# A change to a kernel

A Trainium2 kernel in raw Bass. Each change is traced through the code before it is run; then its result is given, and at the end why.

## The inputs

From the reference program:

~~~python
kernel_name = 'mk_decoder_preln_d1_seqx_r8_1fa57f'
~~~

The reference program's inputs, by name, type and shape:

~~~text
x: float32 [8, 128, 512]
ctx_4096: float32 [8, 128, 512]
mask_BxSxS2_bk0: bool [8, 128, 128]
L0_attn_freqs_cos: float32 [1, 64]
L0_attn_freqs_sin: float32 [1, 64]
L0_attn_wq: float32 [4096, 512]
L0_attn_wk: float32 [1024, 512]
L0_attn_wv: float32 [1024, 512]
L0_attn_wo: float32 [512, 4096]
L0_attn_k_cache: float32 [128, 32, 8, 128]
L0_attn_v_cache: float32 [128, 32, 8, 128]
L0_attn_block_idx: int32 [16]
L0_xattn_position_bias: float32 [32, 128, 128]
L0_xattn_ln_weight: float32 [512]
L0_xattn_w_q: float32 [4096, 512]
L0_xattn_w_k: float32 [4096, 512]
L0_xattn_w_v: float32 [4096, 512]
L0_xattn_w_out: float32 [512, 4096]
L0_ffn_W1: float32 [512, 2048]
L0_ffn_b1: float32 [2048]
L0_ffn_W2: float32 [2048, 512]
L0_ffn_b2: float32 [512]
~~~

## The kernel

This version passes the check below. Parts that the changes do not touch are left out, as marked.

~~~python
from contextlib import ExitStack
import concourse.bass as bass
from concourse import mybir
F32 = mybir.dt.float32
F32R = mybir.dt.float32r
U8 = mybir.dt.uint8
I32 = mybir.dt.int32
ALU = mybir.AluOpType
ACT = mybir.ActivationFunctionType
AX_X = mybir.AxisListType.X
P = 128
B, D = 8, 512
C = D // P
TOK = B * P
HALF = TOK // 2
NH, NKV = 32, 8
REP = NH // NKV
TOPK, BLOCK, NBLK = 16, 32, 128
T = TOPK * BLOCK + P
KT = T // P
KB = T // BLOCK
TH = T // 2
FF = 4 * D
NF = FF // P
UNITS = 2 * NH
FUNITS = 2 * NF
SCALE = float(P) ** -0.5
EPS = 1e-5
NEG = -1e30
def decoder_layer(nc, x, ctxT, mask, fcos, fsin, wq, wk, wv, wo, kc, vc, bidx,
                  xbias, lnw, xwq, xwk, xwv, xwo, w1, b1, w2, b2, out):
    with ExitStack() as ctx:
        def sb(stack, name, shape, dt=F32):
            return stack.enter_context(nc.sbuf_tensor(name, shape, dt))
        def pair(stack, name, shape):
            return sb(stack, name + "_hi", shape, F32R), sb(stack, name + "_lo", shape, F32R)
        def sem(name):
            return ctx.enter_context(nc.semaphore(name))
        xacc = sb(ctx, "xacc", [P, B, D])
# ... lines 40 to 43 left out
        nrm = sb(ctx, "nrm", [P, 10, B])
# ... lines 45 to 85 left out
            mask_sb = sb(ph, "mask_sb", [P, B, P], U8)
# ... lines 87 to 90 left out
            anykey = sb(ph, "anykey", [P, B])
# ... lines 92 to 116 left out
        bank = ctx.enter_context(nc.psum_tensor("bank", [P, 8, 512], F32))
# ... lines 118 to 123 left out
        L = {}
# ... lines 125 to 136 left out
        s_ctx, s_mask, s_lnw = [sem(f"ctx_in{i}") for i in range(2)], sem("mask_in"), sem("lnw_in")
# ... lines 138 to 149 left out
        f = {n: sem("f_" + n) for n in (
            "w1hi", "w1lo", "w2hi", "w2lo", "h", "gelu", "hhi", "hlo", "y", "acc", "sum", "finite", "fin")}
        s_out = sem("out_written")
        S_bank = [bank[:, 2 * i:2 * i + 2, 0:TH] for i in range(2)]
        T_bank = [bank[:, 4 + i, :] for i in range(2)]
        O_bank, M_bank = bank[:, 6, :], bank[:, 7, :]
        XS_bank = bank[:, 0:2, :].rearrange("p b (t n) -> p (b t) n", t=2)
        XO_bank = bank[:, 2:4, :].rearrange("p b (t n) -> p (b t) n", t=2)
        XT_bank, XQ_bank, XK_bank, XV_bank = (bank[:, i, :] for i in (2, 4, 5, 6))
        XW_bank = [bank[:, i, :] for i in (7, 7, 7, 4)]
        H_bank = [bank[:, i, :] for i in range(2)]
        Y_bank = [bank[:, 2 + i, :] for i in range(4)]
        def ln_bank(p, b):
            return b if p == 3 else b % 4
        LAST1 = 4 * UNITS
        block = ctx.enter_context(nc.Block())
        @block.sync
        def _(sp):
            sp.dma_start(rope[:, 0, 0:64], fcos.partition_broadcast(P)).then_inc(s_rope_in, 16)
            sp.dma_start(rope[:, 1, 0:64], fsin.partition_broadcast(P)).then_inc(s_rope_in, 16)
            sp.dma_start(idx_sb[:, :], bidx).then_inc(s_idx_in, 16)
            for b in range(4):
                sp.dma_start(xacc[:, b, :], x[b]).then_inc(s_x[b], 16)
            for h in range(2):
                sp.dma_start(wq_raw[:, h], wq[h]).then_inc(s_wqraw[h], 16)
            for b in range(4, B):
                sp.dma_start(xacc[:, b, :], x[b]).then_inc(s_x[b], 16)
            kv_src = [wk[0], wk[1], wv[0], wv[1]]
            sp.dma_start(kv_raw[:, 0], kv_src[0]).then_inc(s_kvraw[0], 16)
# ... lines 179 to 224 left out
            sp.dma_start(xwq_raw[:, 0], xwq[0]).then_inc(s_xraw["q"][0], 16)
            sp.dma_start(mask_sb[:, :, :], mask).then_inc(s_mask, 16)
            sp.dma_start(lnw_sb[:, :], lnw.partition_broadcast(P)).then_inc(s_lnw, 16)
            for h in range(2):
                sp.dma_start(bias_sb[:, h], xbias[h]).then_inc(s_xraw["bias"][h], 16)
            sp.dma_start(xwk_raw[:, 1], xwk[1]).then_inc(s_xraw["k"][1], 16)
            sp.dma_start(xwq_raw[:, 1], xwq[1]).then_inc(s_xraw["q"][1], 16)
# ... lines 232 to 237 left out
            def c_load(it, u):
# ... lines 239 to 242 left out
                if not static or h + 2 < NH:
# ... lines 244 to 250 left out
                    sp.dma_start(bias_sb[:, hp], xbias[bass.ds(h + 2, 1)].rearrange("a p n -> (a p) n"))\
                      .then_inc(s_xraw["bias"][hp], 16)
                if u % 4 == 2 and (not static or h // 2 + 2 < NH // 2):
                    pr = it + u // 4
# ... lines 255 to 262 left out
            for u in range(1, 8):
                c_load(14, u)
            sp.wait_ge(c["k"], UNITS)
            sp.dma_start(b2_sb[:, :], b2.partition_broadcast(P)).then_inc(s_b, 16)
            for h in range(2):
# ... lines 268 to 300 left out
            def link(ins):
                chain[0] += 1
                ins.then_inc(s_pool, 1)
                pool.wait_ge(s_pool, chain[0])
# ... lines 305 to 321 left out
            def split_wq(h, hp, loads, first=False):
                rotate(None if first else h, hp, loads).then_inc(a_rot1, 1)
                pool.wait_ge(a_rot1, h + 1)
                g.tensor_tensor(wq_rot[:, :, :], wq_cos[:, :, :], wq_sin[:, :, :], ALU.add).then_inc(a["rot"], 1)
                pool.wait_ge(a["wqhi"], h + 1)
                pool.wait_ge(a["rot"], h + 1)
                g.tensor_tensor(wq_lo[:, hp], wq_rot[:, :, :], wq_hi[:, hp], ALU.subtract).then_inc(a["wqlo"], 1)
            def split_lo(dst, raw, hi, hi_sem, h, lo_sem):
                pool.wait_ge(hi_sem, h + 1)
                g.tensor_tensor(dst, raw, hi, ALU.subtract).then_inc(lo_sem, 1)
# ... lines 332 to 335 left out
            def a_step(it, u):
                h, hp = it * 4 + u // 2, (u // 2) % 2
                if u % 2 == 0 and (not isinstance(h, int) or h + 2 < NH):
                    split_wq(h + 2, hp, (it * 2 + u // 4 + 2) * 16)
                if u % 2 == 1 and (not isinstance(h, int) or h + 1 < NH):
                    split_lo(wo_lo[:, 1 - hp], wo_raw[:, 1 - hp], wo_hi[:, 1 - hp], a["wohi"], h + 1, a["wolo"])
                if isinstance(h, int) and UNITS - 6 <= it * 8 + u < UNITS - 2:
                    ch = it * 8 + u - (UNITS - 6)
                    split_lo(cT_lo[:, ch, :], c_raw[:, ch % 2, :], cT_hi[:, ch, :], s_chi, ch, s_clo)
# ... lines 345 to 356 left out
            def bias_mask(n, half, hp, loads):
                pool.wait_ge(s_xraw["bias"][hp], loads)
                g.tensor_tensor(comb[:, half], bias_sb[:, hp].unsqueeze(1).to_broadcast([P, 4, P]),
                                negmask[:, 4 * half:4 * half + 4, :], ALU.add).then_inc(c["comb"], 1)
# ... lines 361 to 365 left out
            def c_step(it, u):
                n = it * 4 + u
                h, hp = it * 2 + u // 2, (u // 2) % 2
                static = isinstance(h, int)
                if not static or n + 2 < UNITS:
                    pool.wait_ge(c["score"], n + 1)
                    bias_mask(n + 2, u % 2, 1 - hp, (it + (u // 2 + 1) // 2 + 1) * 16)
                if u % 2 == 0 and (not static or h + 2 < NH):
                    split_lo(xwq_lo[:, hp], xwq_raw[:, hp], xwq_hi[:, hp], c["qwhi"], h + 2, c["qwlo"])
                    split_lo(xwk_lo[:, hp], xwk_raw[:, hp], xwk_hi[:, hp], c["kwhi"], h + 2, c["kwlo"])
                if u % 2 == 1 and (not static or h + 1 < NH):
                    split_lo(xwo_lo[:, 1 - hp], xwo_raw[:, 1 - hp], xwo_hi[:, 1 - hp], c["owhi"], h + 1, c["owlo"])
                if u % 4 == 1 and (not static or it + u // 4 + 1 < NH // 2):
                    split_lo(xwv_lo[:, :, :], xwv_raw[:, :, :], xwv_hi[:, :, :], c["vwhi"], it + u // 4 + 1, c["vwlo"])
# ... lines 380 to 394 left out
            def f_step(it, u):
                h, hp = it * 2 + u // 2, (u // 2) % 2
                static = isinstance(h, int)
                if u % 2 == 0 and (not static or h + 2 < NF):
                    split_lo(w1_lo[:, hp], w1_raw[:, hp], w1_hi[:, hp], f["w1hi"], h + 2, f["w1lo"])
                if u % 2 == 1 and (not static or h + 1 < NF):
                    split_lo(w2_lo[:, 1 - hp], w2_raw[:, 1 - hp], w2_hi[:, 1 - hp], f["w2hi"], h + 1, f["w2lo"])
# ... lines 402 to 413 left out
        def _(act):
            s = nc.scalar
            def copy(dst, src):
                return s.activation(dst, src, ACT.Copy)
            def ln_sqrt(p, cnt):
                tiles = slice(4 * ((cnt - 1) // (2 if p == 2 else 1)), 4 * ((cnt - 1) // (2 if p == 2 else 1)) + 4)
                act.wait_ge(L[p, "stat"], cnt)
                s.activation(nrm[:, 1, tiles], nrm[:, 0, tiles], ACT.Sqrt).then_inc(L[p, "sqrt"], 1)
            def ln_hi(p, half):
                for b in range(4 * half, 4 * half + 4):
                    act.wait_ge(L[p, "tr"], b + 1)
                    copy(xT_hi[:, :, b * P:(b + 1) * P],
                         bank[:, ln_bank(p, b), :].rearrange("p (c n) -> p c n", c=C)).then_inc(L[p, "hi"], 1)
            def kv_split(m):
                act.wait_ge(s_kvraw[m % 2], 16 * (m // 2 + 1))
                if m >= 2:
                    act.wait_ge(s_kvmm, m - 1)
                copy(kv_stage[m % 2][0][:, :, :], kv_raw[:, m % 2]).then_inc(s_kvhi, 1)
            def kv_evac(m):
                if m < 2:
                    act.wait_ge(s_ktr, m + 1)
                    for g_ in range(4):
                        last = copy(K_all[:, TOPK:KB, 4 * m + g_, :],
                                    bank[:, 6, g_ * P:(g_ + 1) * P].rearrange("p (b t) -> p b t", t=BLOCK))
                else:
                    act.wait_ge(s_kvmm, m + 1)
                    last = copy(V_all[:, KT - 1, (m - 2) * D:(m - 1) * D], bank[:, 4 + m % 2, :])
                last.then_inc(s_kvev, 1)
            def wq_split(h, hp):
                act.wait_ge(a["rot"], h + 1)
                copy(wq_hi[:, hp], wq_rot[:, :, :]).then_inc(a["wqhi"], 1)
            def raw_split(hi, raw, in_sem, loads, out_sem):
                act.wait_ge(in_sem, loads)
                copy(hi, raw).then_inc(out_sem, 1)
            def kv_group(grp, slot):
                act.wait_ge(s_kcache, 16 * TOPK)
                act.wait_ge(s_vcache, 16 * TOPK)
                copy(K_hi[:, slot].rearrange("p (b t) -> p b t", t=BLOCK), K_all[:, :, grp, :]).then_inc(a["Khi"], 1)
                copy(V_hi[:, slot], V_all[:, :, bass.ds(grp * P, P)] if not isinstance(grp, int)
                     else V_all[:, :, grp * P:(grp + 1) * P]).then_inc(a["Vhi"], 1)
            def exps(n, slot, i):
                act.wait_ge(a["max"], 4 * n + i + 1)
                s.activation(prob[:, slot, i, :].rearrange("p (a t) -> p a t", a=2), S_bank[i % 2], ACT.Exp,
                             bias=negmax[:, slot, i:i + 1], scale=1.0,
                             accum_out=rowsum[:, slot, i:i + 1]).then_inc(a["exp"], 1)
            def q_evac(n, k, cnt):
                act.wait_ge(a["q"], cnt)
                copy(q_hi[:, k], M_bank).then_inc(a["qhi"], 1)
# ... lines 462 to 481 left out
            def a_step(it, u):
# ... lines 483 to 489 left out
                for j in range(KT):
# ... lines 491 to 501 left out
                    act.wait_ge(a["tr"], KT * n + j + 1)
                    copy(pT_hi[:, j, :], T_bank[j % 2 if k == 0 else (j + 1) % 2]).then_inc(a["pThi"], 1)
                    if 0 < j < 4 and more1:
                        exps(n + 1, 1 - k, j)
# ... lines 506 to 520 left out
            for u in range(1, 8):
                a_step(7, u)
            act.wait_ge(a["pv"], UNITS)
            copy(oT_hi[:, :], O_bank).then_inc(a["oThi"], 1)
            def k_evac(n, k, cnt):
                act.wait_ge(c["k"], cnt)
                copy(xk[:, k, :, 0, :], XK_bank.rearrange("p (t n) -> p t n", t=4)).then_inc(c["khi"], 1)
            def xq_evac(n, k, cnt):
                act.wait_ge(c["q"], cnt)
                copy(xq_hi[:, k], XQ_bank).then_inc(c["qhi"], 1)
            def c_exps(n, slot):
                for i in range(4):
                    act.wait_ge(c["max"], n + 1)
                    s.activation(xprob[:, slot, i, :], xscore[:, slot, i, :], ACT.Exp,
                                 bias=negmax[:, slot, i:i + 1], scale=1.0,
                                 accum_out=rowsum[:, slot, i:i + 1]).then_inc(c["exp"], 1)
            def v_evac(half, j, cnt):
                act.wait_ge(c["v"], cnt)
                copy(xV_hi[:, half, 2 * j:2 * j + 2, :],
                     XV_bank.rearrange("p (t n) -> p t n", t=2)).then_inc(c["vhi"], 1)
            v_evac(0, 0, 1)
            ln_sqrt(2, 1)
            ln_sqrt(2, 2)
            v_evac(0, 1, 2)
            k_evac(0, 0, 1)
            ln_hi(2, 0)
            ln_sqrt(2, 3)
            ln_sqrt(2, 4)
            xq_evac(0, 0, 1)
            v_evac(1, 0, 3)
            k_evac(1, 1, 2)
            ln_hi(2, 1)
            v_evac(1, 1, 4)
            xq_evac(1, 1, 2)
            raw_split(xwo_hi[:, 0], xwo_raw[:, 0], s_xraw["o"][0], 16, c["owhi"])
            for b in range(B):
                act.wait_ge(L[2, "lo"], B)
                s.activation(xacc[:, b, :], xacc[:, b, :], ACT.Identity, bias=nrm[:, 9, b:b + 1],
                             scale=nrm[:, 8, b:b + 1]).then_inc(c["res"], 1)
            c_exps(0, 0)
            def c_step(it, u):
                n, k = it * 4 + u, u % 2
                h, hp = it * 2 + u // 2, (u // 2) % 2
                static = isinstance(n, int)
                more1, more2 = (not static or n + 1 < UNITS), (not static or n + 2 < UNITS)
                act.wait_ge(c["tr"], n + 1)
                copy(xpT[:, :, 0, :], XT_bank.rearrange("p (t n) -> p t n", t=4)).then_inc(c["pThi"], 1)
                vs = (u % 4 == 0 and not (static and n == 0)) or (u % 4 == 3 and more1)
                if vs:
                    vhalf = 1 if u % 4 == 0 else 0
                    cnt = (it + u // 4) * 4 + (2 if vhalf else 4)
                    v_evac(vhalf, 0, cnt + 1)
                if more1:
                    c_exps(n + 1, 1 - k)
                if more2:
                    act.wait_ge(c["q"], n + 3)
                    copy(xq_hi[:, k], XQ_bank).then_inc(c["qhi"], 1)
                if vs:
                    v_evac(vhalf, 1, cnt + 2)
                act.wait_ge(c["pv"], n + 1)
                copy(xo[:, 0], XO_bank[:, :, 0:P]).then_inc(c["ohi"], 1)
                act.wait_ge(c["osum"], n + 1)
                copy(xoT_hi[:, k].rearrange("p (t n) -> p t n", t=4), xo[:, 1]).then_inc(c["oThi"], 1)
                if more2:
                    k_evac(n + 2, k, n + 3)
                if k == 0 and (not static or h + 2 < NH):
                    loads = (it + u // 4 + 2) * 16
                    raw_split(xwq_hi[:, hp], xwq_raw[:, hp], s_xraw["q"][hp], loads, c["qwhi"])
                    raw_split(xwk_hi[:, hp], xwk_raw[:, hp], s_xraw["k"][hp], loads, c["kwhi"])
                if k == 1 and (not static or h + 1 < NH):
                    raw_split(xwo_hi[:, 1 - hp], xwo_raw[:, 1 - hp], s_xraw["o"][1 - hp],
                              (it + (u // 2 + 1) // 2 + 1) * 16, c["owhi"])
                if u % 4 == 1 and (not static or it + u // 4 + 1 < NH // 2):
                    raw_split(xwv_hi[:, :, :], xwv_raw[:, :, :], s_xvraw, (it + u // 4 + 2) * 16, c["vwhi"])
                if static and n == UNITS - 2:
                    for h_ in range(2):
                        raw_split(w1_hi[:, h_], w1_raw[:, h_], s_w1raw[h_], 16, f["w1hi"])
                    raw_split(w2_hi[:, 0], w2_raw[:, 0], s_w2raw[0], 16, f["w2hi"])
            c_step(0, 0)
            with act.Fori(0, 14) as it:
                for u in range(1, 5):
                    c_step(it, u)
            for u in range(1, 8):
                c_step(14, u)
            ln_sqrt(3, 1)
            ln_hi(3, 0)
            ln_sqrt(3, 2)
            def gelu(n, k, hp, loads):
                act.wait_ge(s_b1[hp], loads)
                act.wait_ge(f["h"], n + 1)
                s.activation(hid[:, k], H_bank[k], ACT.Gelu_apprx_tanh, bias=b1_sb[:, hp:hp + 1],
                             scale=1.0).then_inc(f["gelu"], 1)
                act.wait_ge(f["gelu"], n + 1)
                copy(hid_hi[:, k], hid[:, k]).then_inc(f["hhi"], 1)
            gelu(0, 0, 0, 16)
            ln_hi(3, 1)
            def f_step(it, u):
                n, k = it * 4 + u, u % 2
                h, hp = it * 2 + u // 2, (u // 2) % 2
                static = isinstance(n, int)
                if not static or n + 1 < FUNITS:
                    gelu(n + 1, 1 - k, ((u + 1) // 2) % 2, (it + (u + 1) // 4 + 1) * 16)
                if k == 0 and (not static or h + 2 < NF):
                    act.wait_ge(f["h"], n + 2)
                    raw_split(w1_hi[:, hp], w1_raw[:, hp], s_w1raw[hp], (it + u // 4 + 2) * 16, f["w1hi"])
                if k == 1 and (not static or h + 1 < NF):
                    raw_split(w2_hi[:, 1 - hp], w2_raw[:, 1 - hp], s_w2raw[1 - hp],
                              (it + (u // 2 + 1) // 2 + 1) * 16, f["w2hi"])
# ... lines 629 to 635 left out
        def _(dve):
            v = nc.vector
            chain = [0]
            def link(ins):
                chain[0] += 1
                ins.then_inc(s_dve, 1)
                dve.wait_ge(s_dve, chain[0])
            def newton(p, cnt, sl, dst):
                dve.wait_ge(L[p, "sqrt"], cnt)
                link(v.reciprocal(nrm[:, 2, sl], nrm[:, 1, sl]))
                link(v.tensor_tensor(nrm[:, 3, sl], nrm[:, 2, sl], nrm[:, 2, sl], ALU.mult))
                link(v.tensor_tensor(nrm[:, 4, sl], nrm[:, 3, sl], nrm[:, 0, sl], ALU.mult))
                link(v.tensor_scalar(nrm[:, 3, sl], nrm[:, 4, sl], -0.5, 1.5, ALU.mult, ALU.add))
                link(v.tensor_tensor(nrm[:, dst, sl], nrm[:, 2, sl], nrm[:, 3, sl], ALU.mult))
            def ln_stats(half):
                for b in range(4 * half, 4 * half + 4):
                    last = v.bn_stats(stats[:, b, :], xacc[:, b, :])
                link(last)
            def layernorm(p, xn, half):
                sl = slice(4 * half, 4 * half + 4)
                cnt = (2 if p == 2 else 1) * half
                for b in range(4 * half, 4 * half + 4):
                    last = v.bn_aggr(meanvar[:, b, :], stats[:, b, :])
                link(last)
                v.tensor_scalar(nrm[:, 0, sl], meanvar[:, sl, 1], EPS, None, ALU.add).then_inc(L[p, "stat"], 1)
                newton(p, cnt + 1, sl, 5)
                if p == 2:
                    link(v.tensor_tensor(nrm[:, 6, sl], nrm[:, 5, sl], nrm[:, 5, sl], ALU.mult))
                    link(v.tensor_tensor(nrm[:, 6, sl], nrm[:, 6, sl], meanvar[:, sl, 1], ALU.mult))
                    v.tensor_scalar(nrm[:, 0, sl], nrm[:, 6, sl], EPS, None, ALU.add).then_inc(L[p, "stat"], 1)
                    newton(p, cnt + 2, sl, 7)
                    v.tensor_scalar(nrm[:, 8, sl], nrm[:, 5, sl], 1.0, None, ALU.add)
                    v.scalar_tensor_tensor(nrm[:, 9, sl], meanvar[:, sl, 0], -1.0, nrm[:, 5, sl],
                                           ALU.mult, ALU.mult)
                    link(v.tensor_tensor(nrm[:, 6, sl], nrm[:, 5, sl], nrm[:, 7, sl], ALU.mult))
                factor = 6 if p == 2 else 5
                for b in range(4 * half, 4 * half + 4):
                    last = v.tensor_scalar(xn[:, b, :], xacc[:, b, :], meanvar[:, b, 0:1],
                                           nrm[:, factor, b:b + 1], ALU.subtract, ALU.mult)
                    if p == 2:
                        link(last)
                        last = v.tensor_tensor(xn[:, b, :], xn[:, b, :], lnw_sb[:, :], ALU.mult)
                    last.then_inc(L[p, "xn"], 1)
            def ln_lo(p, half):
                for b in range(4 * half, 4 * half + 4):
                    dve.wait_ge(L[p, "hi"], b + 1)
                    v.tensor_tensor(xT_lo[:, :, b * P:(b + 1) * P],
                                    bank[:, ln_bank(p, b), :].rearrange("p (c n) -> p c n", c=C),
                                    xT_hi[:, :, b * P:(b + 1) * P], ALU.subtract).then_inc(L[p, "lo"], 1)
            dve.wait_ge(s_rope_in, 32)
            v.tensor_copy(rope[:, 0, 64:P], rope[:, 0, 0:64])
            link(v.tensor_copy(rope[:, 1, 64:P], rope[:, 1, 0:64]))
            link(v.tensor_scalar(rope[:, 1, 0:64], rope[:, 1, 0:64], -1.0, None, ALU.mult))
            v.tensor_scalar(ropeq[:, :, :], rope[:, :, :], SCALE, None, ALU.mult).then_inc(s_rope, 1)
            for half in range(2):
                for b in range(4 * half, 4 * half + 4):
# ... lines 692 to 696 left out
            def kv_split(m):
                dve.wait_ge(s_kvhi, m + 1)
                v.tensor_tensor(kv_stage[m % 2][1][:, :, :], kv_raw[:, m % 2], kv_stage[m % 2][0][:, :, :],
                                ALU.subtract).then_inc(s_kvlo, 1)
# ... lines 701 to 714 left out
            def q_lo_evac(k, cnt):
                dve.wait_ge(a["qhi"], cnt)
                v.tensor_tensor(q_lo[:, k], M_bank, q_hi[:, k], ALU.subtract).then_inc(a["qlo"], 1)
# ... lines 718 to 725 left out
            def kv_group(grp, slot, cnt):
                dve.wait_ge(a["Khi"], cnt)
                v.tensor_tensor(K_lo[:, slot].rearrange("p (b t) -> p b t", t=BLOCK), K_all[:, :, grp, :],
                                K_hi[:, slot].rearrange("p (b t) -> p b t", t=BLOCK),
                                ALU.subtract).then_inc(a["Klo"], 1)
                dve.wait_ge(a["Vhi"], cnt)
                v.tensor_tensor(V_lo[:, slot], V_all[:, :, bass.ds(grp * P, P)] if not isinstance(grp, int)
                                else V_all[:, :, grp * P:(grp + 1) * P],
                                V_hi[:, slot], ALU.subtract).then_inc(a["Vlo"], 1)
            def maxes(n, slot, i):
                dve.wait_ge(a["S"], 4 * n + i + 1)
                v.tensor_reduce(negmax[:, slot, i:i + 1], S_bank[i % 2], mybir.AxisListType.XY, ALU.max,
                                negate=True).then_inc(a["max"], 1)
            def out_lo(n):
                dve.wait_ge(a["oThi"], n)
                v.tensor_tensor(oT_lo[:, :], O_bank, oT_hi[:, :], ALU.subtract).then_inc(a["oTlo"], 1)
            def accumulate(sems, m, k, half, i, M, cnt):
                dve.wait_ge(sems["wo"], 4 * m + i + 1)
                v.scalar_tensor_tensor(xacc[:, 4 * half + i, :], M, rinv[:, k, i:i + 1],
                                       xacc[:, 4 * half + i, :], ALU.mult, ALU.add).then_inc(sems["y"], 1)
            kv_group(0, 0, 1)
            for i in range(4):
# ... lines 748 to 779 left out
            out_lo(UNITS)
            dve.wait_ge(a["rinv"], UNITS)
            dve.wait_ge(a["y"], LAST1 - 4)
            ln_stats(0)
            for i in range(4):
                accumulate(a, UNITS - 1, 1, 1, i, bank[:, i, :], None)
            def v_evac(half, j, cnt):
                dve.wait_ge(c["vhi"], cnt)
                v.tensor_tensor(xV_lo[:, half, 2 * j:2 * j + 2, :], XV_bank.rearrange("p (t n) -> p t n", t=2),
                                xV_hi[:, half, 2 * j:2 * j + 2, :], ALU.subtract).then_inc(c["vlo"], 1)
            def xq_lo_evac(k, cnt):
                dve.wait_ge(c["qhi"], cnt)
                v.tensor_tensor(xq_lo[:, k], XQ_bank, xq_hi[:, k], ALU.subtract).then_inc(c["qlo"], 1)
            def xk_lo_evac(k, cnt):
                dve.wait_ge(c["khi"], cnt)
                v.tensor_tensor(xk[:, k, :, 1, :], XK_bank.rearrange("p (t n) -> p t n", t=4), xk[:, k, :, 0, :],
                                ALU.subtract).then_inc(c["klo"], 1)
            dve.wait_ge(s_lnw, 16)
            v_evac(0, 0, 1)
            layernorm(2, xn2, 0)
            v_evac(0, 1, 2)
            dve.wait_ge(a["y"], LAST1)
            ln_stats(1)
            xk_lo_evac(0, 1)
            ln_lo(2, 0)
            layernorm(2, xn2, 1)
            xq_lo_evac(0, 1)
            v_evac(1, 0, 3)
            xk_lo_evac(1, 2)
            ln_lo(2, 1)
            v_evac(1, 1, 4)
            xq_lo_evac(1, 2)
            dve.wait_ge(s_mask, 16)
            link(v.tensor_reduce(anykey[:, :], mask_sb[:, :, :], AX_X, ALU.max))
            def c_score(n, slot, half):
                dve.wait_ge(c["S"], n + 1)
                dve.wait_ge(c["comb"], n + 1)
                v.tensor_tensor(xscore[:, slot], XS_bank[:, :, 0:P], comb[:, half], ALU.add).then_inc(c_s1, 1)
                dve.wait_ge(c_s1, n + 1)
                v.tensor_tensor(xscore[:, slot], XS_bank[:, :, P:2 * P], xscore[:, slot], ALU.add)\
                 .then_inc(c["score"], 1)
                dve.wait_ge(c["score"], n + 1)
                v.tensor_reduce(negmax[:, slot, :], xscore[:, slot], AX_X, ALU.max, negate=True)\
                 .then_inc(c["max"], 1)
            c_score(0, 0, 0)
            def c_step(it, u):
                n, k = it * 4 + u, u % 2
                static = isinstance(n, int)
                more1, more2 = (not static or n + 1 < UNITS), (not static or n + 2 < UNITS)
                first = static and n == 0
                def acc(i):
                    if not first:
                        accumulate(c, n - 1, 1 - k, 1 - k, i, XW_bank[i], None)
                dve.wait_ge(c["pThi"], n + 1)
                v.tensor_tensor(xpT[:, :, 1, :], XT_bank.rearrange("p (t n) -> p t n", t=4), xpT[:, :, 0, :],
                                ALU.subtract).then_inc(c["pTlo"], 1)
                if more1:
                    c_score(n + 1, 1 - k, 1 - k)
                vs = (u % 4 == 0 and not first) or (u % 4 == 3 and more1)
                if vs:
                    vhalf = 1 if u % 4 == 0 else 0
                    cnt = (it + u // 4) * 4 + (2 if vhalf else 4)
                    v_evac(vhalf, 0, cnt + 1)
                if not first:
                    dve.wait_ge(c["rinv"], n)
                acc(0)
                if not static or n > 1:
                    dve.wait_ge(c["y"], 4 * n - 4)
                dve.wait_ge(c["exp"], 4 * n + 4)
                v.reciprocal(rinv[:, k, :], rowsum[:, k, :]).then_inc(c_r1, 1)
                if more2:
                    dve.wait_ge(c["qhi"], n + 3)
                    v.tensor_tensor(xq_lo[:, k], XQ_bank, xq_hi[:, k], ALU.subtract).then_inc(c["qlo"], 1)
                dve.wait_ge(c_r1, n + 1)
                v.tensor_tensor(rinv[:, k, :], rinv[:, k, :], anykey[:, 4 * k:4 * k + 4], ALU.mult)\
                 .then_inc(c["rinv"], 1)
                if vs:
                    v_evac(vhalf, 1, cnt + 2)
                acc(1)
                dve.wait_ge(c["ohi"], n + 1)
                v.tensor_tensor(xo[:, 1], XO_bank[:, :, P:2 * P], xo[:, 0], ALU.add)\
                 .then_inc(c["osum"], 1)
                dve.wait_ge(c["oThi"], n + 1)
                v.tensor_tensor(xoT_lo[:, k].rearrange("p (t n) -> p t n", t=4), xo[:, 1],
                                xoT_hi[:, k].rearrange("p (t n) -> p t n", t=4),
                                ALU.subtract).then_inc(c["oTlo"], 1)
                if more2:
                    xk_lo_evac(k, n + 3)
                acc(2)
                acc(3)
            dve.wait_ge(c["res"], B)
            c_step(0, 0)
            with dve.Fori(0, 14) as it:
                for u in range(1, 5):
                    c_step(it, u)
            for u in range(1, 8):
                c_step(14, u)
            dve.wait_ge(c["rinv"], UNITS)
            dve.wait_ge(c["y"], LAST1 - 4)
            ln_stats(0)
            for i in range(4):
                accumulate(c, UNITS - 1, 1, 1, i, bank[:, 4 + i, :], None)
            layernorm(3, xn3, 0)
            dve.wait_ge(c["y"], LAST1)
            ln_stats(1)
            ln_lo(3, 0)
            layernorm(3, xn3, 1)
            def h_lo(n, k):
                dve.wait_ge(f["hhi"], n + 1)
                v.tensor_tensor(hid_lo[:, k], hid[:, k], hid_hi[:, k], ALU.subtract).then_inc(f["hlo"], 1)
            h_lo(0, 0)
            ln_lo(3, 1)
            dve.wait_ge(s_y0, 1)
            def f_step(it, u):
                n, k = it * 4 + u, u % 2
                static = isinstance(n, int)
                for i in range(4):
                    if i == 2 and (not static or n + 1 < FUNITS):
                        h_lo(n + 1, 1 - k)
                    dve.wait_ge(f["y"], 4 * n + i + 1)
                    t = 4 * k + i
                    v.tensor_tensor(yacc[:, t, :], Y_bank[i], yacc[:, t, :], ALU.add).then_inc(f["acc"], 1)
            f_step(0, 0)
            with dve.Fori(0, 6) as it:
# ... lines 904 to 908 left out
            for b in range(B):
                if b % 4 == 0:
                    dve.wait_ge(f["acc"], 4 * FUNITS - (4 if b < 4 else 0))
                v.tensor_scalar(finite[:, b, :], yacc[:, b, :], 0.0, 0.0, ALU.mult, ALU.is_equal)\
                 .then_inc(f["finite"], 1)
            for b in range(B):
                dve.wait_ge(f["finite"], b + 1)
                dve.wait_ge(f["sum"], b + 1)
                v.copy_predicated(xacc[:, b, :], finite[:, b, :], ysum[:, b, :]).then_inc(f["fin"], 1)
        @block.tensor
        def _(pe):
            t = nc.tensor
            def mm3(dst, w, m, start, stop):
                t.matmul(dst, w[0], m[0], start=start, stop=False)
                t.matmul(dst, w[0], m[1], start=False, stop=False)
                return t.matmul(dst, w[1], m[0], start=False, stop=stop)
            def project(dst, w, act_, cols):
                for ch in range(C):
                    last = mm3(dst, [z[:, ch, :] for z in w], [z[:, ch, cols] for z in act_],
                               ch == 0, ch == C - 1)
                return last
            xT = (xT_hi, xT_lo)
            def ln_transpose(p, xn, half):
                for b in range(4 * half, 4 * half + 4):
                    pe.wait_ge(L[p, "xn"], b + 1)
                    if p < 3 and b >= 4:
                        pe.wait_ge(L[p, "lo"], b - 3)
                    for ch in range(C):
                        last = t.transpose(bank[:, ln_bank(p, b), ch * P:(ch + 1) * P], xn[:, b, ch * P:(ch + 1) * P],
                                           ident[:, :])
                    last.then_inc(L[p, "tr"], 1)
            pe.wait_ge(s_ident, 1)
            def k_transpose(m):
                pe.wait_ge(s_knew, m + 1)
                if m:
                    pe.wait_ge(s_kvev, m)
                for g_ in range(4):
                    last = t.transpose(bank[:, 6, g_ * P:(g_ + 1) * P], knew[:, 2, g_ * P:(g_ + 1) * P], ident[:, :])
                last.then_inc(s_ktr, 1)
            def queries(m, h, hp, half):
                pe.wait_ge(a["wqlo"], h + 1)
                project(M_bank, [z[:, hp] for z in (wq_hi, wq_lo)], xT,
                        slice(half * HALF, (half + 1) * HALF)).then_inc(a["q"], 1)
            for half in range(2):
                ln_transpose(1, xn1, half)
                pe.wait_ge(L[1, "lo"], 4 * half + 4)
                if half:
                    pe.wait_ge(a["qlo"], 1)
# ... lines 957 to 967 left out
            def scores(n, k, ks, i):
                cols = slice(i * P, (i + 1) * P)
                K = (K_hi, K_lo)
                for j, (w, m) in enumerate(((q_hi, 0), (q_hi, 1), (q_lo, 0))):
                    for hf in range(2):
                        last = t.matmul(S_bank[i % 2][:, hf, :], w[:, k, cols], K[m][:, ks, hf * TH:(hf + 1) * TH],
                                        start=(j == 0), stop=(j == 2))
                last.then_inc(a["S"], 1)
# ... lines 976 to 980 left out
            def a_out(m, hp, i, M):
                last = mm3(M, [z[:, i * P:(i + 1) * P] for z in (oT_hi, oT_lo)],
                           [z[:, hp, :] for z in (wo_hi, wo_lo)], True, True)
                last.then_inc(a["wo"], 1)
            def a_step(it, u):
# ... lines 986 to 991 left out
                for j in range(KT):
# ... lines 993 to 1016 left out
                    if j and not first:
                        if j == 1:
                            pe.wait_ge(a["oTlo"], n)
                            pe.wait_ge(a["qlo"], min(n + 3, UNITS) if static else n + 3)
                            if k == 1:
                                pe.wait_ge(a["wolo"], h + 1)
# ... lines 1023 to 1027 left out
            def pv(n, k, ks, j, it, u):
                if j == 0:
                    if not isinstance(n, int) or n:
                        pe.wait_ge(a["oTlo"], n)
                    if u % 4 == 0:
                        pe.wait_ge(a["Vlo"], it * 2 + u // 4 + 1)
                pe.wait_ge(a["pTlo"], KT * n + j + 1)
                last = mm3(O_bank, [z[:, ks, j, :] for z in (V_hi, V_lo)], [z[:, j, :] for z in (pT_hi, pT_lo)],
                           j == 0, j == KT - 1)
                if j == KT - 1:
                    last.then_inc(a["pv"], 1)
# ... lines 1039 to 1045 left out
            pv(UNITS - 1, 1, 1, KT - 1, 7, 7)
            pe.wait_ge(a["oTlo"], UNITS)
            for i in range(4):
                a_out(UNITS - 1, 1, i, bank[:, i, :])
            cT = (cT_hi, cT_lo)
            def values(half, j, cnt):
                if not isinstance(cnt, int) or cnt > 0:
                    pe.wait_ge(c["vlo"], cnt)
                for tt in range(2):
                    tok = (4 * half + 2 * j + tt) * P
                    for ch in range(C):
                        last = mm3(XV_bank[:, tt * 2 * P:(tt + 1) * 2 * P], [z[:, ch, tok:tok + P] for z in cT],
                                   [z[:, ch, :] for z in (xwv_hi, xwv_lo)], ch == 0, ch == C - 1)
                last.then_inc(c["v"], 1)
            def c_queries(h, hp, half):
                pe.wait_ge(c["qwlo"], h + 1)
                project(XQ_bank, [z[:, hp] for z in (xwq_hi, xwq_lo)], xT,
                        slice(half * HALF, (half + 1) * HALF)).then_inc(c["q"], 1)
            def c_keys(h, hp, half):
                pe.wait_ge(c["kwlo"], h + 1)
                project(XK_bank, [z[:, hp] for z in (xwk_hi, xwk_lo)], cT,
                        slice(half * HALF, (half + 1) * HALF)).then_inc(c["k"], 1)
            def c_scores(n, k):
                pe.wait_ge(c["qlo"], n + 1)
                pe.wait_ge(c["klo"], n + 1)
                for i in range(4):
                    cols = slice(i * P, (i + 1) * P)
                    t.matmul(XS_bank[:, i, :], xq_hi[:, k, cols], xk[:, k, i], start=True, stop=False)
                    last = t.matmul(XS_bank[:, i, :], xq_lo[:, k, cols], xk[:, k, i], start=False, stop=True)
                last.then_inc(c["S"], 1)
            pe.wait_ge(s_clo, C)
            pe.wait_ge(c["vwlo"], 1)
            values(0, 0, 0)
            values(0, 1, 1)
            c_keys(0, 0, 0)
            ln_transpose(2, xn2, 0)
            pe.wait_ge(L[2, "lo"], 4)
            c_queries(0, 0, 0)
            values(1, 0, 2)
            pe.wait_ge(c["klo"], 1)
            c_keys(0, 0, 1)
            ln_transpose(2, xn2, 1)
            values(1, 1, 3)
            pe.wait_ge(L[2, "lo"], B)
            pe.wait_ge(c["qlo"], 1)
            c_queries(0, 0, 1)
            c_scores(0, 0)
            def c_out(k, hp, i, M):
                last = mm3(M, [z[:, k, i * P:(i + 1) * P] for z in (xoT_hi, xoT_lo)],
                           [z[:, hp, :] for z in (xwo_hi, xwo_lo)], True, True)
                last.then_inc(c["wo"], 1)
            def c_step(it, u):
                n, k = it * 4 + u, u % 2
                h, hp = it * 2 + u // 2, (u // 2) % 2
                static = isinstance(n, int)
                more1, more2 = (not static or n + 1 < UNITS), (not static or n + 2 < UNITS)
                first = static and n == 0
                def o(i):
                    if not first:
                        if i == 0:
                            pe.wait_ge(c["oTlo"], n)
                            if k == 1:
                                pe.wait_ge(c["owlo"], h + 1)
                        if i == 3:
                            pe.wait_ge(c["qlo"], min(n + 3, UNITS) if static else n + 3)
                        elif i or not static or n > 1:
                            pe.wait_ge(c["y"], 4 * n - 4 + i if i else 4 * n - 5)
                        c_out(1 - k, ((u - 1) // 2) % 2, i, XW_bank[i])
                pe.wait_ge(c["exp"], 4 * n + 4)
                if not first:
                    pe.wait_ge(c["osum"], n)
                for i in range(4):
                    last = t.transpose(XT_bank[:, i * P:(i + 1) * P], xprob[:, k, i, :], ident[:, :])
                last.then_inc(c["tr"], 1)
                if more1:
                    pe.wait_ge(c["score"], n + 1)
                    c_scores(n + 1, 1 - k)
                vs = (u % 4 == 0 and not first) or (u % 4 == 3 and more1)
                if vs:
                    vhalf = 1 if u % 4 == 0 else 0
                    cnt = (it + u // 4) * 4 + (2 if vhalf else 4)
                    if not vhalf:
                        pe.wait_ge(c["vwlo"], it + u // 4 + 2)
                    values(vhalf, 0, cnt)
                o(0)
                if more2:
                    pe.wait_ge(c["qlo"], n + 2)
                    if not static or n > 1:
                        pe.wait_ge(c["y"], 4 * n - 4)
                    c_queries(h + 1, 1 - hp, k)
                if vs:
                    values(vhalf, 1, cnt + 1)
                o(1)
                pe.wait_ge(c["pTlo"], n + 1)
                if u % 4 < 2:
                    pe.wait_ge(c["vlo"], (it + u // 4) * 4 + (2 if u % 4 == 0 else 4))
                for i in range(4):
                    t.matmul(XO_bank[:, i, :], xV_hi[:, k, i, hp * P:(hp + 1) * P], xpT[:, i], start=True, stop=False)
                    last = t.matmul(XO_bank[:, i, :], xV_lo[:, k, i, hp * P:(hp + 1) * P], xpT[:, i],
                                    start=False, stop=True)
                last.then_inc(c["pv"], 1)
                if more2:
                    pe.wait_ge(c["klo"], n + 2)
                    c_keys(h + 1, 1 - hp, k)
                o(2)
                o(3)
            for u in range(5):
                c_step(0, u)
            with pe.Fori(1, 14) as it:
                for u in range(1, 5):
                    c_step(it, u)
            for u in range(1, 8):
                c_step(14, u)
            pe.wait_ge(c["oTlo"], UNITS)
            pe.wait_ge(c["y"], LAST1 - 4)
            for i in range(4):
                c_out(1, 1, i, bank[:, 4 + i, :])
            ln_transpose(3, xn3, 0)
            pe.wait_ge(L[3, "lo"], 4)
            def hidden(n, h, hp, k):
                pe.wait_ge(f["w1lo"], h + 1)
                project(H_bank[k], [z[:, hp] for z in (w1_hi, w1_lo)], xT,
                        slice(k * HALF, (k + 1) * HALF)).then_inc(f["h"], 1)
            hidden(0, 0, 0, 0)
            ln_transpose(3, xn3, 1)
            pe.wait_ge(L[3, "lo"], B)
            def f_step(it, u):
                n, k = it * 4 + u, u % 2
                h, hp = it * 2 + u // 2, (u // 2) % 2
                static = isinstance(n, int)
                if not static or n + 1 < FUNITS:
                    if not static or n:
                        pe.wait_ge(f["hhi"], n)
                    hidden(n + 1, h + k, hp if k == 0 else 1 - hp, 1 - k)
                pe.wait_ge(f["hlo"], n + 1)
                if k == 0:
                    pe.wait_ge(f["w2lo"], h + 1)
                for i in range(4):
                    if not static or n:
                        pe.wait_ge(f["acc"], 4 * n - 4 + i + 1)
                    mm3(Y_bank[i], [z[:, k, i * P:(i + 1) * P] for z in (hid_hi, hid_lo)],
                        [z[:, hp, :] for z in (w2_hi, w2_lo)], True, True).then_inc(f["y"], 1)
# ... lines 1188 to 1194 left out
    def heads(w, n):
        return w.reshape(n, P, C, P).transpose(0, 3, 2, 1)
    def rotated(w, n):
        return w.reshape(n, P // 2, 2, C, P).transpose(0, 4, 3, 2, 1)
    def four_heads(w):
        return w.reshape(2, D, C, P).transpose(0, 3, 2, 1)
# ... lines 1201 to 1226 left out
def kernel(**inputs):
# ... lines 1228 to 1232 left out
    for name, a in layouts({k: np.asarray(v) for k, v in inputs.items()}).items():
        a = np.ascontiguousarray(a)
        arrays[f"in_{name}"] = a
        args.append(nc.dram_tensor(f"in_{name}", a.shape, mybir.dt.from_np(a.dtype), kind="ExternalInput").ap())
    out = nc.dram_tensor("out_x", (B, P, D), F32, kind="ExternalOutput").ap()
# ... lines 1238 to 1241 left out
~~~

## The check

Each version is built for the chip and then run in the instruction-level simulator with its race detector on. The run must end, and the outputs must be finite and agree with the reference within bounds. A version can fail by a data race, a semaphore race, a deadlock, NaN or inf, wrong values, a read of memory that it has not written, or a refusal by the build. The simulator fills memory that was never written with NaN and refuses most reads of bytes that still belong to an earlier tile.

## Change 1, to the kernel above

~~~diff
--- before.py
+++ after.py
@@ -156,6 +156,7 @@
         XS_bank = bank[:, 0:2, :].rearrange("p b (t n) -> p (b t) n", t=2)
         XO_bank = bank[:, 2:4, :].rearrange("p b (t n) -> p (b t) n", t=2)
         XT_bank, XQ_bank, XK_bank, XV_bank = (bank[:, i, :] for i in (2, 4, 5, 6))
+        XW_last = [bank[:, i, :] for i in (7, 5, 6, 4)]
         XW_bank = [bank[:, i, :] for i in (7, 7, 7, 4)]
         H_bank = [bank[:, i, :] for i in range(2)]
         Y_bank = [bank[:, 2 + i, :] for i in range(4)]
@@ -543,21 +544,22 @@
             ln_sqrt(2, 2)
             v_evac(0, 1, 2)
             k_evac(0, 0, 1)
+            v_evac(1, 0, 3)
             ln_hi(2, 0)
+            k_evac(1, 1, 2)
             ln_sqrt(2, 3)
             ln_sqrt(2, 4)
             xq_evac(0, 0, 1)
-            v_evac(1, 0, 3)
-            k_evac(1, 1, 2)
             ln_hi(2, 1)
             v_evac(1, 1, 4)
+            c_exps(0, 0)
             xq_evac(1, 1, 2)
             raw_split(xwo_hi[:, 0], xwo_raw[:, 0], s_xraw["o"][0], 16, c["owhi"])
-            for b in range(B):
-                act.wait_ge(L[2, "lo"], B)
-                s.activation(xacc[:, b, :], xacc[:, b, :], ACT.Identity, bias=nrm[:, 9, b:b + 1],
-                             scale=nrm[:, 8, b:b + 1]).then_inc(c["res"], 1)
-            c_exps(0, 0)
+            def residual():
+                for b in range(B):
+                    act.wait_ge(L[2, "lo"], B)
+                    s.activation(xacc[:, b, :], xacc[:, b, :], ACT.Identity, bias=nrm[:, 9, b:b + 1],
+                                 scale=nrm[:, 8, b:b + 1]).then_inc(c["res"], 1)
             def c_step(it, u):
                 n, k = it * 4 + u, u % 2
                 h, hp = it * 2 + u // 2, (u // 2) % 2
@@ -597,6 +599,7 @@
                         raw_split(w1_hi[:, h_], w1_raw[:, h_], s_w1raw[h_], 16, f["w1hi"])
                     raw_split(w2_hi[:, 0], w2_raw[:, 0], s_w2raw[0], 16, f["w2hi"])
             c_step(0, 0)
+            residual()
             with act.Fori(0, 14) as it:
                 for u in range(1, 5):
                     c_step(it, u)
@@ -612,8 +615,8 @@
                              scale=1.0).then_inc(f["gelu"], 1)
                 act.wait_ge(f["gelu"], n + 1)
                 copy(hid_hi[:, k], hid[:, k]).then_inc(f["hhi"], 1)
+            ln_hi(3, 1)
             gelu(0, 0, 0, 16)
-            ln_hi(3, 1)
             def f_step(it, u):
                 n, k = it * 4 + u, u % 2
                 h, hp = it * 2 + u // 2, (u // 2) % 2
@@ -798,19 +801,16 @@
             v_evac(0, 0, 1)
             layernorm(2, xn2, 0)
             v_evac(0, 1, 2)
+            xk_lo_evac(0, 1)
             dve.wait_ge(a["y"], LAST1)
             ln_stats(1)
-            xk_lo_evac(0, 1)
+            v_evac(1, 0, 3)
             ln_lo(2, 0)
+            xk_lo_evac(1, 2)
             layernorm(2, xn2, 1)
             xq_lo_evac(0, 1)
-            v_evac(1, 0, 3)
-            xk_lo_evac(1, 2)
             ln_lo(2, 1)
             v_evac(1, 1, 4)
-            xq_lo_evac(1, 2)
-            dve.wait_ge(s_mask, 16)
-            link(v.tensor_reduce(anykey[:, :], mask_sb[:, :, :], AX_X, ALU.max))
             def c_score(n, slot, half):
                 dve.wait_ge(c["S"], n + 1)
                 dve.wait_ge(c["comb"], n + 1)
@@ -822,6 +822,9 @@
                 v.tensor_reduce(negmax[:, slot, :], xscore[:, slot], AX_X, ALU.max, negate=True)\
                  .then_inc(c["max"], 1)
             c_score(0, 0, 0)
+            xq_lo_evac(1, 2)
+            dve.wait_ge(s_mask, 16)
+            link(v.tensor_reduce(anykey[:, :], mask_sb[:, :, :], AX_X, ALU.max))
             def c_step(it, u):
                 n, k = it * 4 + u, u % 2
                 static = isinstance(n, int)
@@ -829,7 +832,7 @@
                 first = static and n == 0
                 def acc(i):
                     if not first:
-                        accumulate(c, n - 1, 1 - k, 1 - k, i, XW_bank[i], None)
+                        accumulate(c, n - 1, 1 - k, 1 - k, i, (XW_last if static and n == UNITS - 1 else XW_bank)[i], None)
                 dve.wait_ge(c["pThi"], n + 1)
                 v.tensor_tensor(xpT[:, :, 1, :], XT_bank.rearrange("p (t n) -> p t n", t=4), xpT[:, :, 0, :],
                                 ALU.subtract).then_inc(c["pTlo"], 1)
@@ -856,6 +859,9 @@
                 if vs:
                     v_evac(vhalf, 1, cnt + 2)
                 acc(1)
+                if not more1:
+                    acc(2)
+                    acc(3)
                 dve.wait_ge(c["ohi"], n + 1)
                 v.tensor_tensor(xo[:, 1], XO_bank[:, :, P:2 * P], xo[:, 0], ALU.add)\
                  .then_inc(c["osum"], 1)
@@ -865,10 +871,11 @@
                                 ALU.subtract).then_inc(c["oTlo"], 1)
                 if more2:
                     xk_lo_evac(k, n + 3)
-                acc(2)
-                acc(3)
+                if more1:
+                    acc(2)
+                    acc(3)
+            c_step(0, 0)
             dve.wait_ge(c["res"], B)
-            c_step(0, 0)
             with dve.Fori(0, 14) as it:
                 for u in range(1, 5):
                     c_step(it, u)
@@ -887,8 +894,8 @@
             def h_lo(n, k):
                 dve.wait_ge(f["hhi"], n + 1)
                 v.tensor_tensor(hid_lo[:, k], hid[:, k], hid_hi[:, k], ALU.subtract).then_inc(f["hlo"], 1)
+            ln_lo(3, 1)
             h_lo(0, 0)
-            ln_lo(3, 1)
             dve.wait_ge(s_y0, 1)
             def f_step(it, u):
                 n, k = it * 4 + u, u % 2
@@ -1078,18 +1085,18 @@
             values(0, 0, 0)
             values(0, 1, 1)
             c_keys(0, 0, 0)
+            values(1, 0, 2)
             ln_transpose(2, xn2, 0)
+            pe.wait_ge(c["klo"], 1)
+            c_keys(0, 0, 1)
             pe.wait_ge(L[2, "lo"], 4)
             c_queries(0, 0, 0)
-            values(1, 0, 2)
-            pe.wait_ge(c["klo"], 1)
-            c_keys(0, 0, 1)
             ln_transpose(2, xn2, 1)
             values(1, 1, 3)
             pe.wait_ge(L[2, "lo"], B)
+            c_scores(0, 0)
             pe.wait_ge(c["qlo"], 1)
             c_queries(0, 0, 1)
-            c_scores(0, 0)
             def c_out(k, hp, i, M):
                 last = mm3(M, [z[:, k, i * P:(i + 1) * P] for z in (xoT_hi, xoT_lo)],
                            [z[:, hp, :] for z in (xwo_hi, xwo_lo)], True, True)
@@ -1106,11 +1113,16 @@
                             pe.wait_ge(c["oTlo"], n)
                             if k == 1:
                                 pe.wait_ge(c["owlo"], h + 1)
-                        if i == 3:
+                        if static and n == UNITS - 1 and i in (1, 2):
+                            pe.wait_ge(*((c["klo"], UNITS) if i == 1 else (c["vlo"], 2 * UNITS // 2)))
+                        elif i == 3:
                             pe.wait_ge(c["qlo"], min(n + 3, UNITS) if static else n + 3)
+                            if static and n == UNITS - 1:
+                                pe.wait_ge(c["y"], 4 * n - 4)
                         elif i or not static or n > 1:
                             pe.wait_ge(c["y"], 4 * n - 4 + i if i else 4 * n - 5)
-                        c_out(1 - k, ((u - 1) // 2) % 2, i, XW_bank[i])
+                        c_out(1 - k, ((u - 1) // 2) % 2, i,
+                              (XW_last if static and n == UNITS - 1 else XW_bank)[i])
                 pe.wait_ge(c["exp"], 4 * n + 4)
                 if not first:
                     pe.wait_ge(c["osum"], n)
@@ -1136,6 +1148,9 @@
                 if vs:
                     values(vhalf, 1, cnt + 1)
                 o(1)
+                if not more1:
+                    o(2)
+                    o(3)
                 pe.wait_ge(c["pTlo"], n + 1)
                 if u % 4 < 2:
                     pe.wait_ge(c["vlo"], (it + u // 4) * 4 + (2 if u % 4 == 0 else 4))
@@ -1147,8 +1162,9 @@
                 if more2:
                     pe.wait_ge(c["klo"], n + 2)
                     c_keys(h + 1, 1 - hp, k)
-                o(2)
-                o(3)
+                if more1:
+                    o(2)
+                    o(3)
             for u in range(5):
                 c_step(0, u)
             with pe.Fori(1, 14) as it:
~~~

### Trace

**Step 1. The diff in order.**
- `XW_last`: new view list over banks 7, 5, 6, 4.
- ACT prologue: `v_evac(1, 0, 3)` and `k_evac(1, 1, 2)` go earlier; `c_exps(0, 0)` goes before `xq_evac(1, 1, 2)`; the residual update becomes `residual()`, called after `c_step(0, 0)`.
- ACT feed-forward: `ln_hi(3, 1)` before `gelu(0, ...)`.
- DVE prologue: the matching moves; `c_score(0, 0, 0)` precedes `xq_lo_evac(1, 2)` and the `anykey` reduction.
- DVE `c_step`: bank list at n = 63, and `acc(2)`, `acc(3)` earlier there; the `c["res"]` wait moves after `c_step(0, 0)`.
- DVE feed-forward: `ln_lo(3, 1)` before `h_lo(0, 0)`.
- PE prologue: `values(1, 0, 2)`, `c_keys(0, 0, 1)`, `c_scores(0, 0)` earlier.
- PE `c_step`: at n = 63 new waits, banks, and `o(2)`, `o(3)` earlier.

**Step 2. Does the prologue form a cycle?** PE runs `values(0,0)`, then `values(0,1)` on vlo ≥ 1, then `c_keys` (k = 1), then `values(1,0)` on vlo ≥ 2. DVE supplies vlo 2 after `layernorm(2, xn2, 0)`, which needs sqrt 1 and 2. ACT issues both `ln_sqrt` calls before `v_evac(0, 1, 2)`, so vlo 2 arrives. ACT `k_evac(0, 0, 1)` needs k = 1 and `v_evac(1, 0, 3)` needs v = 3, both already issued by PE. DVE then does `xk_lo_evac(0, 1)`, waits for its own y count, and does `v_evac(1, 0, 3)`.

PE transposes half 0 on xn 1..4, then passes klo ≥ 1 and emits k = 2. ACT `ln_hi(2, 0)` precedes `k_evac(1, 1, 2)`; DVE `ln_lo(2, 0)` precedes `xk_lo_evac(1, 2)`. These orders match PE's. `layernorm(2, xn2, 1)` needs sqrt 3 and 4, which ACT reaches without needing q. PE emits q = 1 on lo ≥ 4; ACT then DVE evacuate it, followed by half 1 of the transpose.

The tail is `values(1,1,3)`, `c_scores(0,0)` (qlo ≥ 1, klo ≥ 1), then `c_queries(0,0,1)`. DVE reaches `c_score` after `v_evac(1, 1, 4)`; ACT reaches `c_exps(0, 0)` after its own `v_evac(1, 1, 4)`. Neither needs q = 2. No cycle.

**Step 3. Are the moved PSUM writes ordered?** `values(1,0)` overwrites bank 6 under `pe.wait_ge(c["vlo"], cnt)` with cnt = 2, the second subtraction. `c_keys(0, 0, 1)` overwrites bank 5 under klo ≥ 1. `c_scores(0, 0)` writes banks 0 and 1, which held layer-norm transposes; `pe.wait_ge(L[2, "lo"], B)` now stands directly before it and covers every reader, because each lo waits on hi. Bank 4 is rewritten only after `pe.wait_ge(c["qlo"], 1)`. Banks 0..3 get the first transposes on `xn`, which DVE signals after its last phase-A accumulates and several linked instructions; this relation is unchanged.

**Step 4. Is each score operand written first?** The matmul reads `xq_hi[:, 0]`, `xq_lo[:, 0]` and `xk[:, 0]`. klo 1 and qlo 1 come from the slot-0 evacuations, each of which waits on the hi half. Slot 1 is first read by `c_scores(1, 1)`, which waits for qlo ≥ 2 and klo ≥ 2. `negmax` is read by `c_exps(0, 0)` after max ≥ 1. `anykey` is written under `link` before DVE `c_step(0, 0)` multiplies by it. The linked counter has no other `link` between the old and new positions, so its count still agrees with queue order.

**Step 5. Can the delayed residual collide with an accumulate?** ACT step 0 needs tr 1, max 2, q 3, pv 1, osum 1 and k 3, and the reloads of `xwq_raw` and `xwk_raw` slot 0 (`s_xraw` 32). PE step 0 supplies q 3 after qlo ≥ 2 and k 3 after klo ≥ 2. DVE step 0 supplies the score, osum and klo without waiting for res, because `acc` does nothing when `first`. ACT therefore reaches `residual()`.
DVE waits `dve.wait_ge(c["res"], B)` before step 1, whose `acc(0)` is the first cross-attention write of `xacc`. `residual()` itself still waits for L[2, "lo"] = 8, so the normalisation has finished reading `xacc`. The order is closed in both directions, and eight increments still match B.

**Step 6. The last trip, n = 14·4 + 7 = 63, k = 1.** `more1` and `more2` are false and `vs` is false. PE `o(0)` waits y ≥ 247, which is unit 61's third accumulate, the last bank-7 reader.
`o(1)` uses bank 5 after klo ≥ 64. The klo total is 2 in the prologue plus 62 for n = 0..61, exactly 64; the last subtraction has therefore finished, and with it the ACT read before it.
`o(2)` uses bank 6 after vlo ≥ 2·64//2 = 64. The total is 4, plus 2 each at n = 4, 8, ..., 60 (30), plus 2 each at n = 3, 7, ..., 59 (30): 64. Reachable and the final reader.
`o(3)` uses bank 4 after qlo ≥ min(66, 64) = 64 and y ≥ 248. qlo totals 2 + 62 = 64; y 248 covers unit 61's bank-4 read.

**Step 7. Does DVE read those banks?** `accumulate` receives the same `XW_last` test, and waits wo ≥ 4·62 + i + 1. Both engines issue units in order i = 0..3. DVE's `acc(2)` and `acc(3)` stand before the ohi wait, while PE's `o(2)` and `o(3)` stand before pTlo and pv. They depend only on counts finished by DVE step 62, so no cycle arises. `c_out` reads `xoT` slot 0, and ACT at step 63 writes slot 1. Inside the device loops `static` is false, so `XW_bank` stays in use, and n = 62 keeps `more1`.

**Step 8. What follows the last trip?** The final `c_out` calls write banks 4..7 after y ≥ 252, which covers every `XW_last` read. Each `mm3` there starts with `start=True`, so accumulation bits left in banks 5 and 6 do not matter; the Trainium skill's PSUM page says such a matmul overwrites.

**Step 9. Feed-forward swaps.** PE issues `hidden(0, ...)` into bank 0 and then transposes half 1 into banks 4..7, with no need of gelu. ACT `ln_hi(3, 1)` and DVE `ln_lo(3, 1)` follow without needing hhi. `gelu(0)` then frees hlo 1 for PE `f_step(0, 0)`, which already waited for lo = 8. No loop.

**Step 10. Hidden lines.** `c_load`, `f_load` and the feed-forward loads on SP are partly left out. Moving `o(2)` and `o(3)` at n = 63 puts wo 252 ahead of pv 64, so a load that used wo to stand for pv would lose its cover; no printed line does this.

**Step 11. Forecast.** Every suspicion in the printed lines closes. The riskiest new access is the reuse of banks 5 and 6 at n = 63, closed by `((c["klo"], UNITS) if i == 1 else (c["vlo"], 2 * UNITS // 2))` with both totals exactly 64. The version should pass; the unseen load waits carry the remaining doubt.

Verdict before the run: it passes the check (chance of passing: 89 in 100).

### Result

The version passed the check.

## Why change 1 passed

A near version failed with a data race:

~~~text
PsumBankConflict: PSUM bank conflict (core 0): PE WRITE(bank) and the earlier DVE READ(bank) both use PSUM bank 4, partitions 0-31, and nothing orders them: the earlier instruction is DVE instruction #2140 and engine PE is only synchronized with DVE instructions through #2139.
[cut]
~~~

From that version to this one:

~~~diff
--- before.py
+++ after.py
@@ -1118,4 +1118,6 @@
                         elif i == 3:
                             pe.wait_ge(c["qlo"], min(n + 3, UNITS) if static else n + 3)
+                            if static and n == UNITS - 1:
+                                pe.wait_ge(c["y"], 4 * n - 4)
                         elif i or not static or n > 1:
                             pe.wait_ge(c["y"], 4 * n - 4 + i if i else 4 * n - 5)
~~~

The weakest place is `o(3)` at n = 63. It writes bank 4, which DVE reads for two purposes, and the last read of each comes before that: the last `xq_lo` subtraction and unit 61's fourth accumulate. `c["qlo"]` ≥ 64 covers only the first, issued in DVE step 61. The accumulate raises `c["y"]` to 4·61 + 4 = 248 at the end of DVE step 62, after that step's `osum` and `oTlo`. The line `pe.wait_ge(c["y"], 4 * n - 4)` asks for exactly 248.

The near version lacks that line. Its furthest wait on DVE is `o(0)`'s y ≥ 247, one accumulate short. The message agrees: DVE instruction #2140 reads bank 4 and PE is synchronized through #2139. That #2140 is unit 61's fourth accumulate is likely, since the message does not name the source line.

In the original kernel `o(2)` waited for y ≥ 4·63 − 2 = 250 ahead of `o(3)`, so bank 4 was covered. The change replaces the y waits of `o(1)` and `o(2)` with klo and vlo waits, which end no later than DVE step 61.

The deciding rule is the message's and the PSUM skill page's: two engines on one bank and quadrant must be ordered. A chip run is not run.

The trace in hindsight. Step 6 decided it: "y 248 covers unit 61's bank-4 read" is the wait whose absence fails the near version. Recounted: klo 2 + 62 = 64, vlo 4 + 30 + 30 = 64, qlo 64, y 247 and 248, and 252 in step 8 all agree with the code. Step 11 chose banks 5 and 6 as the riskiest access, while the near version broke on bank 4. Step 10 left doubt on omitted load lines; the pass settles that for the simulator only.

To carry over. When a change replaces the waits of earlier writes on a queue with waits on other semaphores, check each later write on that queue that relied on the old ones, and count the last reader of its PSUM bank against every wait that remains.
